# A change to a kernel

A Trainium2 kernel in raw Bass. Each change is traced through the code before it is run; then its result is given, and at the end why.

## The inputs

From the reference program:

~~~python
kernel_name = 'mk_sandwich_d1_jaxref_r4_36eee2'
~~~

The reference program's inputs, by name, type and shape:

~~~text
L0_attn_x: float32 [4, 1024, 512]
L0_attn_w_qkv: float32 [1536, 512]
L0_attn_b_qkv: float32 [1536]
L0_attn_w_out: float32 [512, 512]
L0_attn_b_out: float32 [512]
L0_ffn_gate_w: float32 [512, 1536]
L0_ffn_up_w: float32 [512, 1536]
L0_ffn_down_w: float32 [1536, 512]
L0_ffn_gate_scale: float32 [1536]
L0_ffn_up_scale: float32 [1536]
L0_ffn_down_scale: float32 [512]
~~~

## The kernel

This version passes the check below. Parts that the changes do not touch are left out, as marked.

~~~python
from contextlib import ExitStack
import numpy as np
import concourse.bass as bass
from concourse import mybir
F32 = mybir.dt.float32
F16 = mybir.dt.float16
U32 = mybir.dt.uint32
ALU = mybir.AluOpType
ACT = mybir.ActivationFunctionType
AX = mybir.AxisListType
RMAX = bass.bass_isa.ReduceOp.max
P = 128
D = 512
KT = D // P
I = 1536
IT = I // P
H = 16
DH = D // H
HG = P // DH
TOK = 256
# ... lines 21 to 28 left out
def sandwich(nc, x, w_qkv_t, b_qk, b_v, w_out_t, b_out, gate_w, up_w, down_w, gate_s, up_s, down_s,
# ... lines 30 to 34 left out
    with ExitStack() as ctx:
# ... lines 36 to 39 left out
        wqkv_hi = sb("wqkv_hi", [P, KT, 3 * D], F16)
        wqkv_lo = sb("wqkv_lo", [P, KT, 3 * D], F16)
        wout = sb("wout", [P, KT, D])
        gate_q = sb("gate_q", [P, KT, I], F16)
        up_q = sb("up_q", [P, KT, I], F16)
        down_q = sb("down_q", [P, IT, D], F16)
        mask = sb("mask", [P, H, P])
        decay_q = sb("decay_q", [P, D])
        decay_k = sb("decay_k", [P, D])
# ... lines 49 to 51 left out
        bv = sb("bv", [P, D])
        bo = sb("bo", [P, D])
        ds_t = sb("ds_t", [P, D])
        gs_t = sb("gs_t", [P, IT])
        us_t = sb("us_t", [P, IT])
        small = sb("small", [P, 64])
        eps_t = sb("eps_t", [P, 2, T])
        x_t = sb("x_t", [P, 2, T, D])
        nrm = sb("nrm", [P, T, D])
        x_hl = sb("x_hl", [P, 2, KT, TOK], F16)
        qk = sb("qk", [P, 2 * KT, TOK])
        v32 = sb("v32", [P, T, D])
        v_hl = sb("v_hl", [P, 2, T, D], F16)
        kd = sb("kd", [P, T, D])
        p32 = sb("p32", [P, 2, D])
        o32 = sb("o32", [P, T, D])
        o_t = sb("o_t", [P, T, KT, P])
        y32 = sb("y32", [P, T, D])
        state = sb("state", [P, KT, P])
        state_d = sb("state_d", [P, KT, P])
        x1 = sb("x1", [P, 2, T, D])
# ... lines 73 to 75 left out
        att_pool = sb("att_pool", [P, KT * 3 * D])
        stacks = att_pool[:, 0:2 * H * TOK // 2].bitcast(F16).rearrange(
            "p (s h t) -> p s h t", s=2, h=H)
        split = att_pool[:, 2 * H * TOK // 2:KT * 3 * D].bitcast(F16)
        qk_hl = split.rearrange("p (s k t) -> p s k t", s=2, k=2 * KT)
        pr_hl = split.rearrange("p (s h c) -> p s h c", s=2, h=H)
        w_stage = att_pool[:, :].rearrange("p (k n) -> p k n", k=KT)
        ffn_pool = sb("ffn_pool", [P, 7680])
        h_hl = ffn_pool[:, 0:3072].bitcast(F16).rearrange("p (s k t) -> p s k t", s=2, k=IT)
# ... lines 85 to 90 left out
        bank = [ctx.enter_context(nc.psum_tensor(f"bank{n}", [P, D], F32)) for n in range(8)]
        b_gate, b_up, b_y, b_att = bank[0], bank[1], bank[2], bank[7]
        b_t = [bank[3], bank[4]]
        b_s = [bank[5], bank[6]]
        w_in = [sem(f"w_in{k}") for k in range(KT)]
        bias_in, tab_in, scl_in, wout_in = sem("bias_in"), sem("tab_in"), sem("scl_in"), sem("wout_in")
        f_in = [sem(f"f_in{n}") for n in range(3)]
        chain = sem("chain")
        w_max, w_max_all = sem("w_max"), sem("w_max_all")
        w_hi_d, w_lo_d = sem("w_hi_d"), sem("w_lo_d")
# ... lines 101 to 105 left out
        state_0, eps_d = sem("state_0"), sem("eps_d")
        x_in = [sem("x_in0"), sem("x_in1")]
        y2_free = sem("y2_free")
        q_stacked, k_stacked, stored = sem("q_stacked"), sem("k_stacked"), sem("stored")
# ... lines 110 to 112 left out
        x_hi_d, qk_d, qk_hi_d, v_hi_d, x1_hi_d = sem("x_hi_d"), sem("qk_d"), sem("qk_hi_d"), sem("v_hi_d"), sem("x1_hi_d")
        p_hi_d, o_t_d, silu_d, h_hi_d = sem("p_hi_d"), sem("o_t_d"), sem("silu_d"), sem("h_hi_d")
        x_lo_d, v_d, kd_d, x1_lo_d = sem("x_lo_d"), sem("v_d"), sem("kd_d"), sem("x1_lo_d")
        p_d, carry_d, state_u, o_d, h_d, y_d, y2_d = (sem("p_d"), sem("carry_d"), sem("state_u"), sem("o_d"),
                                                      sem("h_d"), sem("y_d"), sem("y2_d"))
# ... lines 118 to 120 left out
        qk_lo_d, v_lo_d, p_lo_d, h_lo_d = sem("qk_lo_d"), sem("v_lo_d"), sem("p_lo_d"), sem("h_lo_d")
# ... lines 122 to 127 left out
        def piece_in(n):
            w, k = (gate_w, up_w, down_w)[n // 4], n % 4
            if n < 8:
                return w[k * P:(k + 1) * P, :]
            return w[3 * k * P:3 * (k + 1) * P, :].rearrange("(c p) n -> p c n", p=P)
        def stage_for(n):
            return f_stage[n % 3] if n < 8 else f_stage[n % 3].rearrange("p (c n) -> p c n", n=D)
        def piece_out(n):
            if n < 8:
                return (gate_q, up_q)[n // 4][:, n % 4]
            return down_q[:, 3 * (n % 4):3 * (n % 4) + 3].rearrange("p c n -> p (c n)")
        def slots(fori, slot, start, end):
            start()
            slot(0, 0, att=True, ffn=False, nxt=True)
            slot(1, 1, att=True, ffn=True, nxt=True)
            with fori(0, (units - per_seq) // per_seq) as seq:
                for j in range(2, per_seq + 2):
                    slot(seq * per_seq + j, j % per_seq, att=True, ffn=True, nxt=True)
            for s in range(units - per_seq + 2, units + 1):
                slot(s, s % per_seq, att=s < units, ffn=True, nxt=s < last)
            end()
        def early(s):
            return type(s) is int and s < 2
        block = ctx.enter_context(nc.Block())
        @block.sync
        def _(sp):
            def start():
                sp.sem_inc(y2_free, 1)
# ... lines 156 to 161 stand in the diff
                sp.dma_start(wout[:, :, :], w_out_t.rearrange("(k p) n -> p k n", p=P)).then_inc(wout_in, 16)
# ... lines 163 to 170 stand in the diff
                                         qk_hl[DH * j:DH * (j + 1), parts[r], KT * which:KT * (which + 1), :]
                                         ).then_inc(done, 16)
            def store(v, t):
                sp.wait_ge(fin_d, 2 * v + t + 1)
                sp.dma_start(out_u[v, t], y2[:, t]).then_inc(stored, 16)
            def store_last(v):
                store(v, T - 1)
                sp.wait_ge(stored, 16 * T * v + 16 * T)
                sp.sem_inc(y2_free, 1)
            def slot(s, m, att, ffn, nxt):
                if nxt:
# ... lines 182 to 189 stand in the diff
                    stack(s + 1)
                if ffn:
                    store(s - 1, 0)
            slots(sp.Fori, slot, start, lambda: store_last(last))
        @block.scalar
        def _(act):
            def start():
# ... lines 197 to 204 stand in the diff
                split_x(0)
                act.wait_ge(eps_d, 4)
                magic(0)
# ... lines 208 to 216 stand in the diff
                front(0, 2)
# ... lines 218 to 224 stand in the diff
                if 2 <= n < 11:
                    act.wait_ge(f_q_d, n - 1)
                    act.dma_start(stage_for(n + 1), piece_in(n + 1)).then_inc(f_in[(n + 1) % 3], 16)
                act.wait_ge(f_exp_d, n + 1)
                nc.scalar.activation(f_magic[n % 2], f_magic[n % 2], ACT.Relu, scale=E4M3_MAGIC,
                                     bias=small[:, 46:47]).then_inc(f_relu_d, 1)
                act.wait_ge(f_relu_d, n + 1)
                nc.scalar.activation(f_magic[n % 2], f_magic[n % 2], ACT.Identity, bias=small[:, 47:48]
                                     ).then_inc(f_magic_d, 1)
            def front(n, i):
                act.wait_ge(qk_mm, 4 * n + i + 1)
                for j in range(2):
                    o = 2 * i + j
# ... lines 238 to 246 stand in the diff
                    nc.scalar.copy(v_hl[:, 0, t], v32[:, t]).then_inc(v_hi_d, 1)
            def split_x(n):
                for j in range(2):
                    act.wait_ge(x_tr, 2 * n + j + 1)
                    nc.scalar.copy(x_hl[:, 0, 2 * j:2 * j + 2].rearrange("p k t -> p (k t)"),
                                   b_s[j][:, :]).then_inc(x_hi_d, 1)
            def probs_hi(s, c, half):
                if c and half == 0:
                    act.wait_ge(att_mm, 2 * s + 1)
                for g in range(2 * half, 2 * half + 2):
                    act.wait_ge(p_d, 8 * s + 4 * c + g + 1)
                    nc.scalar.copy(pr_hl[:, 0, 4 * g:4 * g + 4].rearrange("p h c -> p (h c)"),
                                   p32[:, g % 2]).then_inc(p_hi_d, 1)
            def silu(v, i):
                act.wait_ge(gate_mm, 6 * v + i + 1)
                if i:
                    act.wait_ge(h_d, 6 * v + i)
                for j in range(2):
                    ins = nc.scalar.activation(sil[:, j], b_gate[:, j * TOK:(j + 1) * TOK], ACT.Silu,
                                               scale=gs_t[:, 2 * i + j:2 * i + j + 1])
                ins.then_inc(silu_d, 1)
            def h_hi(v, i):
                act.wait_ge(h_d, 6 * v + i + 1)
                nc.scalar.copy(h_hl[:, 0, 2 * i:2 * i + 2].rearrange("p k t -> p (k t)"),
                               h32[:, i % 2]).then_inc(h_hi_d, 1)
            def out_t(s, c):
                act.wait_ge(o_tr, 2 * s + c + 1)
                nc.scalar.copy(o_t[:, c].rearrange("p k c -> p (k c)"), b_s[c][:, :]).then_inc(o_t_d, 1)
            def slot(s, m, att, ffn, nxt):
                v = s - 1
                if ffn:
                    for j in range(2):
                        act.wait_ge(x1_tr, 2 * v + j + 1)
                        nc.scalar.copy(x1_hl[:, 0, 2 * j:2 * j + 2].rearrange("p k t -> p (k t)"),
                                       (b_y, b_att)[j][:, :]).then_inc(x1_hi_d, 1)
                if att:
                    probs_hi(s, 0, 0)
                if ffn:
                    silu(v, 0)
                if att:
                    probs_hi(s, 0, 1)
                if ffn:
                    silu(v, 1)
                    h_hi(v, 0)
# ... lines 291 to 297 stand in the diff
                    silu(v, 3)
                    h_hi(v, 2)
                if att:
# ... lines 301 to 308 stand in the diff
                    h_hi(v, 3)
                    silu(v, 5)
                    h_hi(v, 4)
                    h_hi(v, 5)
                if att:
# ... lines 314 to 327 stand in the diff
            slots(act.Fori, slot, start, lambda: None)
        @block.tensor
        def _(pe):
            def transpose_x(n):
                pe.wait_ge(nrm_d[LN_X], 2 * n + 2)
                for j in range(2):
                    for kk in range(2):
                        for t in range(T):
                            ins = nc.tensor.transpose(b_s[j][:, kk * TOK + t * P:kk * TOK + (t + 1) * P],
                                                      nrm[:, t, (2 * j + kk) * P:(2 * j + kk + 1) * P], eye[:, :])
                    ins.then_inc(x_tr, 1)
            def start():
                pe.wait_ge(eye_in, 16)
# ... lines 341 to 345 left out
            def gate_up(v, i):
                if i == 0:
                    pe.wait_ge(x1_lo_d, 2 * v + 2)
                else:
                    pe.wait_ge(silu_d, 6 * v + i)
                for w, b, done in ((gate_q, b_gate, gate_mm), (up_q, b_up, up_mm)):
                    if done is up_mm and i:
                        pe.wait_ge(h_d, 6 * v + i)
                    for j in range(2):
                        o = 2 * i + j
                        for k in range(KT):
                            for part in range(2):
                                ins = nc.tensor.matmul(b[:, j * TOK:(j + 1) * TOK], w[:, k, o * P:(o + 1) * P],
                                                       x1_hl[:, part, k], start=(k == 0 and part == 0),
# ... lines 360 to 387 stand in the diff
                    pe.wait_ge(kd_d, 2 * s + 2)
                else:
                    pe.wait_ge(carry_d, 2 * s + 1)
                if not (c == 0 and type(s) is int and s == 0):
                    pe.wait_ge(state_u, 2 * s + c)
                for g in range(KT):
                    ins = nc.tensor.matmul(b_t[0][:, g * P:(g + 1) * P], qk[:, g, c * P:(c + 1) * P],
                                           state[:, g], start=True, stop=True)
                ins.then_inc(carry_mm, 1)
                for g in range(KT):
                    ins = nc.tensor.matmul(b_t[1][:, g * P:(g + 1) * P], kd[:, c, g * P:(g + 1) * P],
                                           v32[:, c, g * P:(g + 1) * P], start=True, stop=True)
                ins.then_inc(state_mm, 1)
            def attend(s, c):
                pe.wait_ge(p_hi_d, 8 * s + 4 * c + 4)
                pe.wait_ge(p_lo_d, 8 * s + 4 * c + 4)
# ... lines 404 to 407 left out
                for h in range(H):
                    for n, (a, b) in enumerate(((0, 0), (0, 1), (1, 0))):
                        ins = nc.tensor.matmul(b_att[:, h * DH:(h + 1) * DH], pr_hl[:, a, h],
                                               v_hl[:, b, c, h * DH:(h + 1) * DH], start=(n == 0), stop=(n == 2))
                ins.then_inc(att_mm, 1)
            def transpose_o(s, c, nxt):
# ... lines 414 to 416 left out
                elif c == 0:
                    pe.wait_ge(p_d, 8 * s + 8)
                for k in range(KT):
                    ins = nc.tensor.transpose(b_s[c][:, k * P:(k + 1) * P], o32[:, c, k * P:(k + 1) * P], eye[:, :])
                ins.then_inc(o_tr, 1)
            def project(s, c):
                pe.wait_ge(o_t_d, 2 * s + c + 1)
                for k in range(KT):
                    ins = nc.tensor.matmul((b_y, b_att)[c][:, :], o_t[:, c, k], wout[:, k], start=(k == 0),
                                           stop=(k == KT - 1))
                ins.then_inc(out_mm, 1)
            def project_qk(n):
                first = type(n) is int and n == 0
                pe.wait_ge(x_lo_d, 2 * n + 2)
                for i in range(4):
                    if i >= 2:
                        pe.wait_ge(qk_d, 4 * n + i - 1)
                    elif not first:
                        pe.wait_ge((carry_d, state_u)[i], 2 * n)
                    for j in range(2):
                        o = 2 * i + j
                        for k in range(KT):
                            if first and i == 0 and j == 0:
                                pe.wait_ge(w_hi_d, k + 1)
                                pe.wait_ge(w_lo_d, k + 1)
                            for q, (a, b) in enumerate(((0, 0), (0, 1), (1, 0))):
                                ins = nc.tensor.matmul(b_t[i % 2][:, j * TOK:(j + 1) * TOK],
                                                       (wqkv_hi, wqkv_lo)[a][:, k, o * P:(o + 1) * P],
                                                       x_hl[:, b, k], start=(k == 0 and q == 0),
                                                       stop=(k == KT - 1 and q == 2))
                    ins.then_inc(qk_mm, 1)
            def project_v(n):
                if type(n) is int and n == 0:
                    pe.wait_ge(w_hi_d, KT + 1)
                    pe.wait_ge(w_lo_d, KT + 1)
                for t in range(T):
                    pe.wait_ge(qk_d, 4 * n + 3 + t)
                    for k in range(KT):
                        for q, (a, b) in enumerate(((0, 0), (0, 1), (1, 0))):
                            ins = nc.tensor.matmul(b_t[t][:, :], x_hl[:, b, k, t * P:(t + 1) * P],
                                                   (wqkv_hi, wqkv_lo)[a][:, k, 2 * D:3 * D],
                                                   start=(k == 0 and q == 0), stop=(k == KT - 1 and q == 2))
                    ins.then_inc(v_mm, 1)
            def transpose_k(n):
                for c in range(T):
                    pe.wait_ge(v_d, 2 * n + c + 1)
                    for g in range(KT):
                        ins = nc.tensor.transpose(b_t[c][:, g * P:(g + 1) * P],
                                                  qk[:, KT + g, c * P:(c + 1) * P], eye[:, :])
                    ins.then_inc(k_tr, 1)
            def slot(s, m, att, ffn, nxt):
                v = s - 1
                if ffn:
                    pe.wait_ge(nrm_d[LN_X1], 2 * v + 2)
                    for j in range(2):
                        for kk in range(2):
                            for t in range(T):
                                ins = nc.tensor.transpose((b_y, b_att)[j][:, kk * TOK + t * P:kk * TOK + (t + 1) * P],
                                                          nrm[:, t, (2 * j + kk) * P:(2 * j + kk + 1) * P], eye[:, :])
                        ins.then_inc(x1_tr, 1)
# ... lines 477 to 496 left out
                if nxt:
                    pe.wait_ge(p_d, 8 * s + 8)
# ... lines 499 to 508 left out
                if att:
                    if type(s) is int and s == 0:
# ... lines 511 to 524 left out
        def _(pool):
# ... lines 526 to 531 left out
            def inverse_std_x(n):
                pool.wait_ge(mv_d[LN_X], 2 * n + 2)
                inverse_std(LN_X, n + 1, slice(0, T))
            def start():
                nc.gpsimd.memset(eps_t[:, 0, :], EPS).then_inc(eps_d, 1)
                nc.gpsimd.memset(eps_t[:, 1, :], -0.5).then_inc(eps_d, 1)
                nc.gpsimd.memset(small[:, 46:47], -E4M3_FLOOR).then_inc(eps_d, 1)
                nc.gpsimd.memset(small[:, 47:48], E4M3_FLOOR).then_inc(eps_d, 1)
                nc.gpsimd.memset(state[:, :, :], 0.0).then_inc(state_0, 1)
                pool.wait_ge(eps_d, 4)
                inverse_std_x(0)
                pool.wait_ge(w_max, 1)
                nc.gpsimd.partition_all_reduce(small[:, 6:7], small[:, 5:6], P, RMAX).then_inc(w_max_all, 1)
# ... lines 545 to 557 stand in the diff
                                        ).then_inc(f_sum_d, 1)
            def h_lo(v, i):
                pool.wait_ge(h_hi_d, 6 * v + i + 1)
                nc.gpsimd.tensor_tensor(h_hl[:, 1, 2 * i:2 * i + 2].rearrange("p k t -> p (k t)"), h32[:, i % 2],
                                        h_hl[:, 0, 2 * i:2 * i + 2].rearrange("p k t -> p (k t)"),
                                        ALU.subtract).then_inc(h_lo_d, 1)
            def state_decay(s, c):
                if not (c == 0 and type(s) is int and s == 0):
                    pool.wait_ge(state_u, 2 * s + c)
                nc.gpsimd.tensor_tensor(state_d[:, :, :], state[:, :, :], lam[:, :, :], ALU.mult
                                        ).then_inc(state_dec, 1)
            def probs_lo(s, c, half):
                for g in range(2 * half, 2 * half + 2):
                    pool.wait_ge(p_hi_d, 8 * s + 4 * c + g + 1)
                    nc.gpsimd.tensor_tensor(pr_hl[:, 1, 4 * g:4 * g + 4].rearrange("p h c -> p (h c)"), p32[:, g % 2],
# ... lines 573 to 579 stand in the diff
                                        ALU.subtract).then_inc(qk_lo_d, 1)
            def v_lo(n):
                for t in range(T):
                    pool.wait_ge(v_hi_d, 2 * n + t + 1)
                    nc.gpsimd.tensor_tensor(v_hl[:, 1, t], v32[:, t], v_hl[:, 0, t], ALU.subtract
                                            ).then_inc(v_lo_d, 1)
            def y2_inverse_std(v, t):
                pool.wait_ge(mv_d[LN_Y2], 2 * v + t + 1)
                inverse_std(LN_Y2, 2 * v + t + 1, slice(t, t + 1))
            def final(v, par, t):
                pool.wait_ge(nrm_d[LN_Y2], 2 * v + t + 1)
                nc.gpsimd.tensor_tensor(y2[:, t], x1[:, par, t], y2[:, t], ALU.add).then_inc(fin_d, 1)
            def slot(s, m, att, ffn, nxt):
# ... lines 593 to 599 stand in the diff
                if not early(s):
                    y2_inverse_std(s - 2, 1)
                if att:
                    probs_lo(s, 0, 1)
                if not early(s):
                    final(s - 2, m % 2, 1)
# ... lines 606 to 613 stand in the diff
                    state_decay(s, 1)
                if ffn:
                    h_lo(v, 2)
                if att:
                    probs_lo(s, 1, 0)
                    probs_lo(s, 1, 1)
                if ffn:
# ... lines 621 to 633 stand in the diff
                        inverse_std(LN_Y, 2 * s + t + 1, slice(t, t + 1))
                        pool.wait_ge(nrm_d[LN_Y], 2 * s + t + 1)
# ... lines 636 to 646 stand in the diff
                if nxt:
                    v_lo(s + 1)
                if not ffn:
                    pool.wait_ge(f_max, 1)
                    nc.gpsimd.partition_all_reduce(small[:, 36:41], small[:, 19:24], P, RMAX).then_inc(f_max_all, 1)
            def end():
                y2_inverse_std(last, 1)
                final(last, last % 2, 1)
            slots(pool.Fori, slot, start, end)
        @block.vector
        def _(dve):
            links = [0]
            def link(ins):
                links[0] += 1
                ins.then_inc(chain, 1)
# ... lines 662 to 667 left out
            def prepare_qkv():
                for k in range(KT):
                    dve.wait_ge(w_in[k], 16)
                    nc.vector.tensor_reduce(col(k), w_stage[:, k], AX.X, ALU.max, apply_absolute_value=True)
                dve.wait_ge(bias_in, 16 * N_BIAS)
                nc.vector.tensor_reduce(col(7), bqk[:, :], AX.X, ALU.max, apply_absolute_value=True)
                link(nc.vector.tensor_reduce(col(8), bv[:, :], AX.X, ALU.max, apply_absolute_value=True))
                link(nc.vector.tensor_tensor(col(7), col(7), col(8), ALU.max))
                link(nc.vector.tensor_scalar(col(4), col(7), 1.0 / 256.0, None, ALU.mult))
                nc.vector.tensor_reduce(col(5), col(0, 5), AX.X, ALU.max).then_inc(w_max, 1)
                exponents(0)
                dve.wait_ge(w_max_all, 1)
                power_of_two(col(9), col(6), 2.0 ** -30, 2.0 ** 35)
                link(nc.vector.tensor_scalar(col(10), col(9), 2.0 ** -5, None, ALU.mult))
                nc.vector.reciprocal(col(11), col(10)).then_inc(w_scale_d, 1)
                dve.wait_ge(w_scale_d, 1)
                nc.vector.tensor_scalar(bqk[:, :], bqk[:, :], col(11), None, ALU.mult)
                link(nc.vector.tensor_scalar(bv[:, :], bv[:, :], col(11), None, ALU.mult))
# ... lines 686 to 695 stand in the diff
            def w_lo(n, lo, hi, src):
                dve.wait_ge(w_hi_d, n + 1)
                nc.vector.scalar_tensor_tensor(out=lo, in0=src, scalar=col(11), in1=hi, op0=ALU.mult,
                                               op1=ALU.subtract).then_inc(w_lo_d, 1)
            def exponents(n):
                dve.wait_ge(f_in[n % 3], 16 * (n // 3 + 1))
                if n >= 2:
                    dve.wait_ge(f_q_d, n - 1)
                nc.vector.tensor_scalar(f_magic[n % 2].bitcast(U32), f_stage[n % 3].bitcast(U32), EXPONENT, None,
                                        ALU.bitwise_and).then_inc(f_exp_d, 1)
            def rounded(n):
                dve.wait_ge(f_sum_d, n + 1)
                nc.vector.tensor_tensor(piece_out(n), f_stage[n % 3], f_magic[n % 2], ALU.subtract
                                        ).then_inc(f_q_d, 1)
            def maximum(n):
                dve.wait_ge(f_q_d, n + 1)
                nc.vector.tensor_reduce(col(24 + n), piece_out(n), AX.X, ALU.max, apply_absolute_value=True
                                        ).then_inc(f_max_d, 1)
            def quant(n):
                exponents(n)
                rounded(n - 1)
                if n >= 2:
                    maximum(n - 2)
            def scale_h():
# ... lines 720 to 727 left out
                link(nc.vector.tensor_tensor(col(50), col(36), col(37), ALU.mult))
                link(nc.vector.tensor_tensor(col(51), col(39), col(40), ALU.mult))
                link(nc.vector.scalar_tensor_tensor(out=col(52), in0=col(50), scalar=float(D * D), in1=col(51),
                                                    op0=ALU.mult, op1=ALU.mult))
                power_of_two(col(53), col(52), 2.0 ** -60, 2.0 ** 100)
                link(nc.vector.tensor_scalar(col(54), col(53), 2.0 ** -14, None, ALU.mult))
                link(nc.vector.reciprocal(col(55), col(54)))
                link(nc.vector.tensor_reduce(col(56), col(36, 3), AX.X, ALU.max))
                link(nc.vector.tensor_scalar(col(57), col(56), E4M3_NAN, 0.0, ALU.mult, ALU.mult))
                nc.vector.tensor_scalar(us_t[:, :], us_t[:, :], col(55), None, ALU.mult)
                link(nc.vector.tensor_scalar(ds_t[:, :], ds_t[:, :], col(54), col(57), ALU.mult, ALU.add))
# ... lines 739 to 743 left out
            def normalise(ln, dst, src, t):
                nc.vector.tensor_scalar(dst, src, mv[:, ln, t, 0:1], rstd[:, ln, 1, t:t + 1], ALU.subtract,
                                        ALU.mult).then_inc(nrm_d[ln], 1)
# ... lines 747 to 754 left out
            def x_lo(n):
                for j in range(2):
                    dve.wait_ge(x_hi_d, 2 * n + j + 1)
                    nc.vector.tensor_tensor(x_hl[:, 1, 2 * j:2 * j + 2].rearrange("p k t -> p (k t)"), b_s[j][:, :],
                                            x_hl[:, 0, 2 * j:2 * j + 2].rearrange("p k t -> p (k t)"),
                                            ALU.subtract).then_inc(x_lo_d, 1)
            def start():
                moments_x(0, 0)
                normalise_x(0, 0)
                prepare_qkv()
                rounded(0)
                exponents(2)
                rounded(1)
                maximum(0)
                quant(3)
                for t in range(T):
                    v_sum(0, t)
                quant(4)
# ... lines 773 to 778 stand in the diff
                    if not (type(s) is int and s == 0 and c == 0 and g < 2):
                        dve.wait_ge(p_lo_d, 8 * s + 4 * c + g - 1)
                    nc.vector.tensor_tensor(p32[:, g % 2], b_s[g % 2][:, :],
                                            mask[:, HG * g:HG * (g + 1)].rearrange("p h c -> p (h c)"),
                                            ALU.mult).then_inc(p_d, 1)
            def product(v, i):
                dve.wait_ge(up_mm, 6 * v + i + 1)
                dve.wait_ge(silu_d, 6 * v + i + 1)
                if i >= 2:
                    dve.wait_ge(h_lo_d, 6 * v + i - 1)
                for j in range(2):
                    ins = nc.vector.scalar_tensor_tensor(out=h32[:, i % 2, j * TOK:(j + 1) * TOK],
                                                         in0=b_up[:, j * TOK:(j + 1) * TOK],
                                                         scalar=us_t[:, 2 * i + j:2 * i + j + 1], in1=sil[:, j],
                                                         op0=ALU.mult, op1=ALU.mult)
                ins.then_inc(h_d, 1)
            def carry_and_state(s, c, m):
                dve.wait_ge(carry_mm, 2 * s + c + 1)
                nc.vector.tensor_tensor(o32[:, c], b_t[0][:, :], decay_q[:, :], ALU.mult).then_inc(carry_d, 1)
                dve.wait_ge(state_mm, 2 * s + c + 1)
                dve.wait_ge(state_dec, 2 * s + c + 1)
                if m == per_seq - 1 and c == T - 1:
                    nc.vector.memset(state[:, :, :], 0.0).then_inc(state_u, 1)
                else:
                    for j in range(HG):
                        r = slice(DH * j, DH * (j + 1))
                        ins = nc.vector.tensor_tensor(
                            state[r, :, r], b_t[1][r, :].rearrange("p (g n) -> p g n", g=KT)[:, :, r],
                            state_d[r, :, r], ALU.add)
                    ins.then_inc(state_u, 1)
# ... lines 809 to 815 left out
            def k_decay(n, c):
                dve.wait_ge(k_tr, 2 * n + c + 1)
                nc.vector.tensor_tensor(kd[:, c], b_t[c][:, :], decay_k[:, :], ALU.mult).then_inc(kd_d, 1)
            def y_moments(s, t):
                first = type(s) is int and s == 0
                dve.wait_ge(out_mm, 2 * s + t + 1)
                if first and t == 0:
                    dve.wait_ge(wout_in, 32)
                if not first:
                    dve.wait_ge(x1_d, 2 * s)
                nc.vector.scalar_tensor_tensor(out=y32[:, t], in0=(b_y, b_att)[t][:, :], scalar=col(13),
                                               in1=bo[:, :], op0=ALU.mult, op1=ALU.add).then_inc(y_d, 1)
# ... lines 828 to 838 left out
            def y2_scale(v, t):
                dve.wait_ge(down_mm, 2 * v + t + 1)
                dve.wait_ge(y2_free, v + 1)
                nc.vector.tensor_tensor(y2[:, t], (b_gate, b_up)[t][:, :], ds_t[:, :], ALU.mult
# ... lines 843 to 849 left out
            def slot(s, m, att, ffn, nxt):
                v = s - 1
                if ffn:
                    for j in range(2):
                        dve.wait_ge(x1_hi_d, 2 * v + j + 1)
                        nc.vector.tensor_tensor(x1_hl[:, 1, 2 * j:2 * j + 2].rearrange("p k t -> p (k t)"),
                                                (b_y, b_att)[j][:, :],
                                                x1_hl[:, 0, 2 * j:2 * j + 2].rearrange("p k t -> p (k t)"),
                                                ALU.subtract).then_inc(x1_lo_d, 1)
                if att:
                    masked(s, 0, 0)
                    carry_and_state(s, 0, m)
                if not early(s):
                    y2_moments(s - 2, 1)
                if ffn:
                    product(v, 0)
                if att:
                    masked(s, 0, 1)
                if not early(s):
                    y2_normalise(s - 2, 1)
# ... lines 870 to 876 stand in the diff
                    product(v, 2)
                if att:
                    out_sum(s, 0)
                    masked(s, 1, 0)
                if nxt:
                    normalise_x(s + 1, (m + 1) % 2)
                if ffn:
# ... lines 884 to 891 stand in the diff
                    product(v, 4)
                if nxt:
                    x_lo(s + 1)
                if att:
                    out_sum(s, 1)
# ... lines 897 to 909 stand in the diff
                    y2_scale(v, 0)
                    y2_moments(v, 0)
# ... lines 912 to 922 stand in the diff
                    v_sum(s + 1, 1)
                if att:
                    x1_normalise(s, m, 1)
                if ffn:
                    y2_scale(v, 1)
                if nxt:
# ... lines 929 to 936 stand in the diff
                y2_moments(last, 1)
                y2_normalise(last, 1)
            slots(dve.Fori, slot, start, end)
CONSTS = {}
def constants():
    first = 2.0 ** (-2.0 ** (-(np.log2(H) - 3)))
    slopes = np.array([first ** (i + 1) for i in range(H)], dtype=np.float32)
    lam = np.exp(-slopes).astype(np.float64)
    pos = np.arange(P, dtype=np.float64)
    diff = pos[None, :] - pos[:, None]
    mask = np.where(diff[:, None, :] >= 0, lam[None, :, None] ** np.maximum(diff, 0.0)[:, None, :], 0.0)
    per_channel = np.repeat(lam, DH)
    rows = (lam ** P).reshape(H // HG, HG).repeat(DH, axis=1).T
    return {
        "mask_c": mask * 2.0 ** -P_SHIFT,
# ... lines 952 to 956 left out
def kernel(L0_attn_x, L0_attn_w_qkv, L0_attn_b_qkv, L0_attn_w_out, L0_attn_b_out, L0_ffn_gate_w, L0_ffn_up_w,
# ... lines 958 to 966 left out
    laid = {
        "x": x.reshape(-1, D),
        "w_qkv_t": np.asarray(L0_attn_w_qkv).T,
        "b_qk": columns(b_qkv[:2 * D]),
        "b_v": rows(b_qkv[2 * D:]),
# ... lines 972 to 987 left out
    args["out"] = nc.dram_tensor("out_x", (x.shape[0] * x.shape[1], D), F32, kind="ExternalOutput").ap()
# ... lines 989 to 991 left out
~~~

## The check

Each version is built for the chip and then run in the instruction-level simulator with its race detector on. The run must end, and the outputs must be finite and agree with the reference within bounds. A version can fail by a data race, a semaphore race, a deadlock, NaN or inf, wrong values, a read of memory that it has not written, or a refusal by the build. The simulator fills memory that was never written with NaN and refuses most reads of bytes that still belong to an earlier tile.

## Change 1, to the kernel above

~~~diff
--- before.py
+++ after.py
@@ -156,6 +156,8 @@
                 sp.dma_start(x_t[:, 0], x_u[0]).then_inc(x_in[0], 16)
                 for k in range(KT):
                     sp.dma_start(w_stage[:, k], w_qkv_t[k * P:(k + 1) * P, :]).then_inc(w_in[k], 16)
+                for n in range(3):
+                    sp.dma_start(stage_for(n), piece_in(n)).then_inc(f_in[n], 16)
                 for dst, src in ((mask[:, :, :], mask_c), (decay_q[:, :], decay_q_c),
                                  (decay_k[:, :], decay_k_c), (lam[:, :, :], lam_c)):
                     sp.dma_start(dst, src).then_inc(tab_in, 16)
@@ -163,8 +165,8 @@
                 sp.dma_start(bo[:, :], b_out).then_inc(wout_in, 16)
             def stack(n):
                 for which, done, parts in ((0, q_stacked, (0, 1, 0, 1)), (1, k_stacked, (0, 0, 1, 1))):
-                    sp.wait_ge(qk_hi_d, 4 * n + 2 + 2 * which)
-                    sp.wait_ge(qk_lo_d, 4 * n + 2 + 2 * which)
+                    sp.wait_ge(qk_hi_d, 4 * n - 2 + 2 * which)
+                    sp.wait_ge(qk_lo_d, 4 * n - 2 + 2 * which)
                     for j in range(HG):
                         for r in range(4):
                             sp.dma_start(stacks[DH * r:DH * (r + 1), which, j::HG, :],
@@ -182,8 +184,6 @@
                     if not (type(s) is int and s == 0):
                         sp.wait_ge(x1_d, 2 * s)
                     sp.dma_start(x_t[:, (m + 1) % 2], x_u[s + 1]).then_inc(x_in[(m + 1) % 2], 16)
-                if not ffn:
-                    stack(0)
                 if not early(s):
                     store_last(s - 2)
                 if nxt:
@@ -197,8 +197,6 @@
                 act.dma_start(eye[:, :], eye_c).then_inc(eye_in, 16)
                 act.dma_start(bqk[:, :], b_qk).then_inc(bias_in, 16)
                 act.dma_start(bv[:, :], b_v).then_inc(bias_in, 16)
-                for n in range(3):
-                    act.dma_start(stage_for(n), piece_in(n)).then_inc(f_in[n], 16)
                 act.dma_start(gs_t[:, :], gate_s).then_inc(scl_in, 16)
                 act.dma_start(us_t[:, :], up_s).then_inc(scl_in, 16)
                 act.dma_start(ds_t[:, :], down_s).then_inc(scl_in, 16)
@@ -208,9 +206,8 @@
                 act.wait_ge(w_scale_d, 1)
                 for k in range(KT):
                     w_hi(wqkv_hi[:, k, 0:2 * D], w_stage[:, k, 0:2 * D])
+                w_hi(wqkv_hi[:, :, 2 * D:3 * D], w_stage[:, :, 2 * D:3 * D])
                 magic(1)
-                w_hi(wqkv_hi[:, :, 2 * D:3 * D], w_stage[:, :, 2 * D:3 * D])
-                act.wait_ge(w_lo_d, KT + 1)
                 front(0, 0)
                 front(0, 1)
                 magic(2)
@@ -218,7 +215,8 @@
                 front(0, 3)
                 magic(3)
                 v_hi(0)
-                magic(4)
+                for n in (4, 5, 6):
+                    magic(n)
             def w_hi(dst, src):
                 nc.scalar.activation(dst, src, ACT.Copy, scale=small[:, 11:12]).then_inc(w_hi_d, 1)
             def magic(n):
@@ -238,9 +236,10 @@
                     ins = nc.scalar.activation(qk[:, o], b_t[i % 2][:, j * TOK:(j + 1) * TOK],
                                                ACT.Identity, bias=bqk[:, o:o + 1])
                 ins.then_inc(qk_d, 1)
-                act.wait_ge(qk_d, 4 * n + i + 1)
-                nc.scalar.copy(qk_hl[:, 0, 2 * i:2 * i + 2].rearrange("p k t -> p (k t)"),
-                               qk[:, 2 * i:2 * i + 2].rearrange("p k t -> p (k t)")).then_inc(qk_hi_d, 1)
+                if not (type(n) is int and n == 0):
+                    act.wait_ge(qk_d, 4 * n + i + 1)
+                    nc.scalar.copy(qk_hl[:, 0, 2 * i:2 * i + 2].rearrange("p k t -> p (k t)"),
+                                   qk[:, 2 * i:2 * i + 2].rearrange("p k t -> p (k t)")).then_inc(qk_hi_d, 1)
             def v_hi(n):
                 for t in range(T):
                     act.wait_ge(v_d, 2 * n + t + 1)
@@ -291,7 +290,7 @@
                     silu(v, 2)
                     h_hi(v, 1)
                 if not ffn:
-                    magic(5)
+                    magic(7)
                 if att:
                     probs_hi(s, 1, 0)
                 if ffn:
@@ -301,8 +300,6 @@
                     probs_hi(s, 1, 1)
                 if ffn:
                     silu(v, 4)
-                else:
-                    magic(6)
                 if nxt:
                     split_x(s + 1)
                 if ffn:
@@ -314,14 +311,13 @@
                     out_t(s, 0)
                     out_t(s, 1)
                 if not ffn:
-                    magic(7)
+                    magic(8)
                 if nxt:
                     for i in range(4):
                         front(s + 1, i)
                         if not ffn and i % 2:
-                            magic(8 + i // 2)
+                            magic(9 + i // 2)
                 if not ffn:
-                    magic(10)
                     magic(11)
                 if nxt:
                     v_hi(s + 1)
@@ -360,28 +356,36 @@
                                                        stop=(k == KT - 1 and part == 1))
                     ins.then_inc(done, 1)
             def down(v, t):
-                pe.wait_ge(h_hi_d, 6 * v + 6)
-                pe.wait_ge(h_lo_d, 6 * v + 6)
+                if t == 0:
+                    pe.wait_ge(h_d, 6 * v + 6)
+                    pe.wait_ge(h_lo_d, 6 * v + 5)
                 for k in range(IT):
+                    if t == 0 and k == IT - 2:
+                        pe.wait_ge(h_hi_d, 6 * v + 6)
+                        pe.wait_ge(h_lo_d, 6 * v + 6)
                     for part in range(2):
                         ins = nc.tensor.matmul((b_gate, b_up)[t][:, :], h_hl[:, part, k, t * P:(t + 1) * P],
                                                down_q[:, k], start=(k == 0 and part == 0),
                                                stop=(k == IT - 1 and part == 1))
                 ins.then_inc(down_mm, 1)
             def scores(s, c, half):
-                if c == 0 and half == 0:
-                    pe.wait_ge(q_stacked, 256 * s + 256)
-                    pe.wait_ge(k_stacked, 256 * s + 256)
-                    if not (type(s) is int and s == 0):
-                        pe.wait_ge(o_t_d, 2 * s)
+                first = type(s) is int and s == 0
+                if c == 0 and half == 0 and not first:
+                    pe.wait_ge(q_stacked, 256 * s)
+                    pe.wait_ge(k_stacked, 256 * s)
+                    pe.wait_ge(o_t_d, 2 * s)
                 for g in range(2 * half, 2 * half + 2):
                     if c or half:
                         pe.wait_ge(p_d, 8 * s + 4 * c + g - 1)
                     for j in range(HG):
                         h = HG * g + j
-                        ins = nc.tensor.matmul(b_s[g % 2][:, j * P:(j + 1) * P],
-                                               stacks[:, 1, h, c * P:(c + 1) * P],
-                                               stacks[:, 0, h, c * P:(c + 1) * P], start=True, stop=True)
+                        if first:
+                            k_t = qk[DH * j:DH * (j + 1), KT + g, c * P:(c + 1) * P]
+                            q_t = qk[DH * j:DH * (j + 1), g, c * P:(c + 1) * P]
+                        else:
+                            k_t = stacks[:, 1, h, c * P:(c + 1) * P]
+                            q_t = stacks[:, 0, h, c * P:(c + 1) * P]
+                        ins = nc.tensor.matmul(b_s[g % 2][:, j * P:(j + 1) * P], k_t, q_t, start=True, stop=True)
                     ins.then_inc(score_mm, 1)
             def carry_and_state(s, c):
                 if c == 0:
@@ -545,13 +549,11 @@
                 pool.wait_ge(state_0, 1)
                 quant_sum(0)
                 quant_sum(1)
-                qk_lo(0, 0)
-                qk_lo(0, 1)
                 quant_sum(2)
-                qk_lo(0, 2)
-                qk_lo(0, 3)
                 quant_sum(3)
                 v_lo(0)
+                for n in (4, 5, 6):
+                    quant_sum(n)
             def quant_sum(n):
                 pool.wait_ge(f_magic_d, n + 1)
                 nc.gpsimd.tensor_tensor(f_stage[n % 3], f_stage[n % 3], f_magic[n % 2], ALU.add
@@ -573,7 +575,7 @@
                                             pr_hl[:, 0, 4 * g:4 * g + 4].rearrange("p h c -> p (h c)"),
                                             ALU.subtract).then_inc(p_lo_d, 1)
             def qk_lo(n, i):
-                pool.wait_ge(qk_hi_d, 4 * n + i + 1)
+                pool.wait_ge(qk_hi_d, 4 * n + i - 3)
                 nc.gpsimd.tensor_tensor(qk_hl[:, 1, 2 * i:2 * i + 2].rearrange("p k t -> p (k t)"),
                                         qk[:, 2 * i:2 * i + 2].rearrange("p k t -> p (k t)"),
                                         qk_hl[:, 0, 2 * i:2 * i + 2].rearrange("p k t -> p (k t)"),
@@ -593,7 +595,6 @@
                 v = s - 1
                 if att:
                     if not ffn:
-                        quant_sum(4)
                         pool.wait_ge(tab_in, 16 * N_TAB)
                     state_decay(s, 0)
                     probs_lo(s, 0, 0)
@@ -606,8 +607,6 @@
                 if ffn:
                     for i in range(2):
                         h_lo(v, i)
-                else:
-                    quant_sum(5)
                 if nxt:
                     inverse_std_x(s + 1)
                 if att:
@@ -621,13 +620,13 @@
                     for i in range(3, 6):
                         h_lo(v, i)
                 else:
-                    quant_sum(6)
                     quant_sum(7)
+                    quant_sum(8)
                 if nxt:
                     for i in range(4):
                         qk_lo(s + 1, i)
                         if not ffn and i == 1:
-                            quant_sum(8)
+                            quant_sum(9)
                 for t in range(T):
                     if att:
                         pool.wait_ge(mv_d[LN_Y], 2 * s + t + 1)
@@ -636,11 +635,11 @@
                         nc.gpsimd.tensor_tensor(x1[:, m % 2, t], x_t[:, m % 2, t], y32[:, t], ALU.add
                                                 ).then_inc(x1_d, 1)
                         if not ffn and t == 0:
-                            quant_sum(9)
+                            quant_sum(10)
                         pool.wait_ge(mv_d[LN_X1], 2 * s + t + 1)
                         inverse_std(LN_X1, 2 * s + t + 1, slice(t, t + 1))
-                        if not ffn:
-                            quant_sum(10 + t)
+                        if not ffn and t == 0:
+                            quant_sum(11)
                     if ffn and t == 0:
                         y2_inverse_std(v, 0)
                         final(v, (m + 1) % 2, 0)
@@ -686,10 +685,10 @@
                 x_lo(0)
                 w_lo(0, wqkv_lo[:, 0, 0:2 * D], wqkv_hi[:, 0, 0:2 * D], w_stage[:, 0, 0:2 * D])
                 w_lo(1, wqkv_lo[:, 1, 0:2 * D], wqkv_hi[:, 1, 0:2 * D], w_stage[:, 1, 0:2 * D])
-                exponents(1)
                 for k in range(2, KT):
                     w_lo(k, wqkv_lo[:, k, 0:2 * D], wqkv_hi[:, k, 0:2 * D], w_stage[:, k, 0:2 * D])
                 w_lo(KT, wqkv_lo[:, :, 2 * D:3 * D], wqkv_hi[:, :, 2 * D:3 * D], w_stage[:, :, 2 * D:3 * D])
+                exponents(1)
                 link(nc.vector.tensor_tensor(col(12), col(10), col(10), ALU.mult))
                 link(nc.vector.scalar_tensor_tensor(out=col(13), in0=col(12), scalar=2.0 ** P_SHIFT, in1=col(10),
                                                     op0=ALU.mult, op1=ALU.mult))
@@ -773,6 +772,8 @@
                 dve.wait_ge(tab_in, 16 * N_TAB)
                 for c in range(T):
                     k_decay(0, c)
+                quant(5)
+                quant(6)
             def masked(s, c, half):
                 for g in range(2 * half, 2 * half + 2):
                     dve.wait_ge(score_mm, 8 * s + 4 * c + g + 1)
@@ -870,7 +871,7 @@
                 if ffn:
                     product(v, 1)
                 else:
-                    quant(5)
+                    quant(7)
                 if nxt:
                     moments_x(s + 1, (m + 1) % 2)
                 if ffn:
@@ -884,8 +885,6 @@
                     product(v, 3)
                 if att:
                     masked(s, 1, 1)
-                if not ffn:
-                    quant(6)
                 if att:
                     carry_and_state(s, 1, m)
                 if ffn:
@@ -897,13 +896,13 @@
                 if ffn:
                     product(v, 5)
                 else:
-                    for n in (7, 8, 9):
+                    for n in (8, 9, 10):
                         quant(n)
                 if att:
                     y_moments(s, 0)
                     y_normalise(s, 0)
                     if not ffn:
-                        quant(10)
+                        quant(11)
                     x1_moments(s, m, 0)
                     x1_normalise(s, m, 0)
                 if ffn:
@@ -912,11 +911,12 @@
                     y2_normalise(v, 0)
                 if att:
                     y_moments(s, 1)
+                    if not ffn:
+                        rounded(11)
+                        maximum(10)
                     y_normalise(s, 1)
                 if nxt:
                     v_sum(s + 1, 0)
-                if not ffn:
-                    quant(11)
                 if att:
                     x1_moments(s, m, 1)
                 if nxt:
@@ -929,8 +929,6 @@
                     for c in range(T):
                         k_decay(s + 1, c)
                 if not ffn:
-                    rounded(11)
-                    maximum(10)
                     maximum(11)
                     scale_h()
             def end():
~~~

### Trace

1. The diff, in order.
 - SP `start`: loads of pieces 0..2 into `f_stage`, `f_in[n]` += 16, moved here from ACT.
 - `stack(n)`: thresholds on `qk_hi_d` and `qk_lo_d` drop by 4; `stack(0)` is gone.
 - ACT `start`: `w_hi` for V goes before `magic(1)`; `act.wait_ge(w_lo_d, KT + 1)` is removed; `magic(5)` and `magic(6)` come early.
 - `front(0, i)`: no hi copy. Later magics are renumbered 7..11.
 - `down`: waits are split around `k == IT - 2`.
 - `scores`: unit 0 reads `qk` (F32, 32 partitions) into `b_s` (banks 5, 6); other units wait for `256 * s`.
 - Pool and DVE: `qk_lo` thresholds shift by 4; `quant_sum`, `quant` and `exponents(1)` move.

2. Do the shifted counts match? `front(1, 0..3)` now brings `qk_hi_d` to 1..4. `qk_lo(1, i)` waits for 4 + i - 3 = i + 1. `stack(1)` waits for 2, then 4. For n=2 the thresholds are 6 and 8, against `front(2, 1)` and `front(2, 3)`. One stack gives 4 * 4 * 16 = 256 per semaphore, so `scores(1)` at 256 and `scores(2)` at 512 match stack(1) and stack(2). The counts agree.

3. Does removing the `w_lo_d` wait expose `w_stage`? The pool `att_pool` has 6144 floats: `stacks` takes 0..4095, `split` 4096..6143, and `w_stage` all of it. `front(0, i)` no longer writes `qk_hl`, so the first overwrite is `pr_hl` in `probs_hi(0,0,0)`. That waits for `p_d`, which follows `score_mm`. PE issues scores after `project_v(0)`, whose line `pe.wait_ge(w_lo_d, KT + 1)` covers every read of `w_stage` by DVE. The removal is safe.

4. Is `qk` written before the scores of unit 0 read it? The stacked waits are gone. `project_v(0)` executes `pe.wait_ge(qk_d, 4 * n + 3 + t)`, that is 3 then 4, so all four fronts have landed. The start of PE is partly left out, but `k_decay(0, c)` in the DVE start needs `transpose_k(0)`, which needs `v_d` and so `project_v(0)`. For the overwrite, `front(1, 0)` waits for `qk_mm` 5, and the Trainium skill's TensorE page states that matmuls complete in program order; `project_qk(1)` follows `x_lo(1)`, which follows `masked(0,1,1)`. The reads are closed on both sides.

5. Can the start deadlock?
 - ACT runs magic(0), five `w_hi`, magic(1). DVE runs exponents(0), the five `w_lo`, then exponents(1); `w_lo(KT)` needs `w_hi_d` 5, now issued before magic(1).
 - exponents(3) needs `f_in[0]` 32, issued by magic(2) after `f_q_d` 1 from rounded(0).
 - quant(4) needs piece 4 from magic(3), with `f_q_d` 2.
 - quant(5) needs piece 5 from magic(4), with `f_q_d` 3; rounded(4) needs quant_sum(4), which follows `v_lo(0)`.
 - quant(6) needs piece 6 from magic(5), with `f_q_d` 4. magic(6) loads piece 7 after `f_q_d` 5, from rounded(4).
 The start ends with exponents(6), rounded(5) and maximum(4) done.

6. Slot 0.
 - quant(7): piece 7 is already requested, rounded(6) has quant_sum(6) from the start, and magic(7) gets `f_exp_d` 8.
 - quant(8): piece 8 from magic(7); rounded(7) from quant_sum(7).
 - quant(9): piece 9 from magic(8), after `out_t(0, 1)`, whose `out_sum` is earlier on DVE.
 - quant(10): piece 10 from magic(9), after `front(1, 1)`; rounded(9) needs quant_sum(9), after `qk_lo(1, 1)`.
 - quant(11), after `y_normalise(0, 0)`: piece 11 from magic(10), `f_q_d` 9 and 10 are set; quant_sum(10) follows `x1` of t=0.
 - rounded(11) needs quant_sum(11), which follows the LN_X1 inverse std that `x1_moments(0, 0)` feeds.
 No cycle appears among the printed lines; lines 499 to 508 of PE are left out.

7. Do the `f_stage` slots stay safe? Piece n+1 overwrites slot (n+1)%3, last used by piece n-2, after `f_q_d >= n - 1`, the count of rounded(n-2). For n=6, piece 7 in slot 1 replaces piece 4 at `f_q_d` 5. SP's first loads meet empty slots, and ACT's second load on each `f_in` follows the first one's consumption. No fault here.

8. `down`: `h_d` 6v+6 means product 5 has read `b_up`, and it waited for `silu_d`, so `b_gate` is free. `h_lo_d` 6v+5 implies h_hi(0..4), hence k=0..9; k=10, 11 get the full counts, and t=1 inherits them. This is sound.

9. Are the new operands of `scores(0, c, half)` correct in value? Head h = 4g + j occupies channels 128g + 32j, which is `qk[DH * j:DH * (j + 1), g]` for q and `KT + g` for k. The output is keys by queries, `[128, 128]` at columns j*128, as with the stacks. The four stacked parts sum hi/lo products to the same F32 product. Values agree. Row starts 0, 32, 64, 96 with 32 rows are legal positions.

10. Does anything order the four writes into one bank? For g=0, c=0: j=0 uses rows 0..31 and writes `b_s[0][:, 0:128]`; j=1 uses rows 32..63 and writes columns 128..255; j=2 rows 64..95, columns 256..383; j=3 rows 96..127, columns 384..511. All four go to bank 5, on all four partition quadrants, and no wait separates them; only j=3 carries `.then_inc(score_mm, 1)`. The old form contracted all 128 partitions, so each matmul occupied every row group and could not run beside the next. With 32-row operands the matmuls sit in distinct row groups, which the Trainium skill says run concurrently, starting about 4 ns apart.

11. Does in-order completion rescue step 10? The Trainium skill's PSUM page states that different row tiles cannot access one bank at the same time and that software must synchronise them; disjoint columns do not help, and writes of 4 or more fp32 columns raise the collision error. Here each write has 128 columns. Completion order does not prevent overlap in time. The same pattern recurs for g=1 in bank 6 and for all eight groups of unit 0. The `p_d` waits stand between groups, not between heads, so nothing closes it.

12. The only fault found is the unordered row-tile writes into `b_s[g % 2]`, met at the first scores of unit 0, on every schedule. Semaphore counts, slot reuse and the aliased pool hold. The remaining doubt is whether the race detector treats two queue-ordered matmuls of one engine in different row tiles as a PSUM bank conflict; if it does not, the values should agree. The forecast is a data race on bank 5.

Verdict before the run: it fails with a data race (chance of passing: 29 in 100).

### Result

The version failed with a data race.

~~~text
PsumBankConflict: PSUM bank conflict (core 0): PE WRITE(bank5) and the earlier PE WRITE(bank5) both use PSUM bank 5, partitions 0-31, and nothing orders them: the earlier instruction is PE instruction #137 and engine PE is only synchronized with PE instructions through #128. PSUM collision: two Tensor Engine matmuls from different row tiles (stationary operands at SBUF partitions 0 and 32, tiling mode 32x128) write the same PSUM bank quadrant (partitions 0-127 and 0-127) without ordering. The PE array runs different row tiles of one tiling mode concurrently; on trn2 this is NRT error 1004 (PSUM_COLLISION) at 4 or more fp32 columns per matmul and silently wrong sums at 1-2 columns.
Prior Instruction I-1663 :  PE Matmult wait:S[state_0]>=1 out=[dt.float32@bank5_set:[[512, 128], [1, 128]]] in=[dt.float32@qk_set:[[2048, 32], [1, 128]], dt.float32@qk_set+1024:[[2048, 32], [1, 128]]] start_tensor_calc=True stop_tensor_calc=True tile_size=(32, 128) tile_position=(0, 0) 
Current Instruction I-1664 :  PE Matmult out=[dt.float32@bank5_set+128:[[512, 128], [1, 128]]] in=[dt.float32@qk_set+65536:[[2048, 32], [1, 128]], dt.float32@qk_set+66560:[[2048, 32], [1, 128]]] start_tensor_calc=True stop_tensor_calc=True tile_size=(32, 128) tile_position=(32, 0) 
~~~

## Trying a fix

Steps 10 and 11 found this. I-1663 and I-1664 are heads j=0 and j=1 of g=0: tiles (0, 0) and (32, 0), columns 0 and 128 of bank5, with PE synchronised only through #128. A repair must make each head wait for the previous one's completion. No other printed matmul uses 32-row operands.

~~~diff
--- before.py
+++ after.py
@@ -108,4 +108,5 @@
         y2_free = sem("y2_free")
         q_stacked, k_stacked, stored = sem("q_stacked"), sem("k_stacked"), sem("stored")
+        head_mm = sem("head_mm")
         x_tr, qk_mm, v_mm, x1_tr, k_tr = sem("x_tr"), sem("qk_mm"), sem("v_mm"), sem("x1_tr"), sem("k_tr")
         score_mm, carry_mm, state_mm, att_mm = sem("score_mm"), sem("carry_mm"), sem("state_mm"), sem("att_mm")
@@ -381,4 +382,6 @@
                         h = HG * g + j
                         if first:
+                            if j:
+                                pe.wait_ge(head_mm, 3 * (4 * c + g) + j)
                             k_t = qk[DH * j:DH * (j + 1), KT + g, c * P:(c + 1) * P]
                             q_t = qk[DH * j:DH * (j + 1), g, c * P:(c + 1) * P]
@@ -387,4 +390,6 @@
                             q_t = stacks[:, 0, h, c * P:(c + 1) * P]
                         ins = nc.tensor.matmul(b_s[g % 2][:, j * P:(j + 1) * P], k_t, q_t, start=True, stop=True)
+                        if first and j < HG - 1:
+                            ins.then_inc(head_mm, 1)
                     ins.then_inc(score_mm, 1)
             def carry_and_state(s, c):
~~~

Heads 0 to 2 each raise `head_mm`; heads 1 to 3 wait for 3 * (4 * c + g) + j, which counts exactly the increments already issued, so no deadlock follows. Consecutive groups use different banks, and groups two apart are ordered through `score_mm` and `p_d`. The new semaphore takes one more of the 256 on the core, of which some are reserved. What remains is a fault that the early race hid, perhaps in the moved quantisation or in left-out lines; the trace found none, so a pass is likely. Chance of passing: 83 in 100.

The patched version passed the check.

The run confirms that `head_mm` orders the four heads of each unit-0 group. The patched version was not run on a chip. The patch cures the fault; it gives up overlap between heads within a group, while unit 0 still needs no stacks. The sentence before the patch, "A repair must make each head wait", is too strong: giving each row tile its own bank, with reuse ordered, would also do, in `scores` and `masked`.

## Why change 1 failed

The deciding rule is in the message and in the Trainium skill's PSUM page: different row tiles may not write one bank at the same time, and software must order them. Before the change, every score matmul took stacked operands that span all 128 partitions, so no separate row tiles formed. A run on a chip would be exposed to the fault too: each matmul writes 128 fp32 columns, past the 4 from which error 1004 is reported.

The trace in hindsight. The forecast was right. Steps 10 and 11 decided it, and both hold. The claim in steps 3 and 4 that the first scores follow `project_v(0)` on PE leans on left-out lines of PE's `start` and `slot`: `k_decay` shows only that `project_v(0)` has to happen. For DVE's reads of `w_stage`, DVE program order closes the matter anyway, since `masked` follows every `w_lo`. Step 6 admits its left-out PE lines, and the pass of the patched version shows no second fault behind the first. The failing result settles step 12's doubt: the checker does report two queue-ordered PE matmuls.

To carry over. When a matmul's contraction is cut from 128 rows to slices of 32 or 64 rows, list the row tile, tiling mode, PSUM bank and partition quadrants of each neighbouring matmul: different row tiles of one tiling mode that write the same quadrant of a bank need different banks, or a wait or an explicit drain between them, even for disjoint columns.
